# A change to a kernel

A Trainium2 kernel in raw Bass. Each change is traced through the code before it is run; then its result is given, and at the end why.

## The inputs

From the reference program:

~~~python
kernel_name = 'mk_pixart_resid_d2_seqx_r8_7837e1'
~~~

The reference program's inputs, by name, type and shape:

~~~text
x: float32 [16, 128, 128]
cond_1024: float32 [16, 128]
ctx_1024: float32 [16, 77, 128]
L0_xcond_attn1_wq: float32 [128, 1024]
L0_xcond_attn1_wk: float32 [128, 1024]
L0_xcond_attn1_wv: float32 [128, 1024]
L0_xcond_attn1_wo: float32 [1024, 128]
L0_xcond_attn1_bo: float32 [128]
L0_xcond_attn2_wq: float32 [128, 1024]
L0_xcond_attn2_wk: float32 [128, 1024]
L0_xcond_attn2_wv: float32 [128, 1024]
L0_xcond_attn2_wo: float32 [1024, 128]
L0_xcond_attn2_bo: float32 [128]
L0_xcond_ff_w1: float32 [128, 1024]
L0_xcond_ff_b1: float32 [1024]
L0_xcond_ff_w2: float32 [512, 128]
L0_xcond_ff_b2: float32 [128]
L0_xcond_norm1_w: float32 [128, 256]
L0_xcond_norm1_b: float32 [256]
L0_xcond_norm2_w: float32 [128, 256]
L0_xcond_norm2_b: float32 [256]
L0_xcond_norm3_w: float32 [128, 256]
L0_xcond_norm3_b: float32 [256]
L0_ffn_sg: float32 [352, 128]
L0_ffn_su: float32 [352, 128]
L0_ffn_sd: float32 [128, 352]
L0_ffn_rg: float32 [7, 352, 128]
L0_ffn_ru: float32 [7, 352, 128]
L0_ffn_rd: float32 [7, 128, 352]
L0_ffn_wr: float32 [7, 128]
L0_ffn_rb: float32 [7]
L1_xcond_q_mu: float32 [1, 1, 128]
L1_xcond_q_logsig: float32 [1, 1, 128]
L1_xcond_lnkv_g: float32 [128]
L1_xcond_lnkv_b: float32 [128]
L1_xcond_lnq_g: float32 [128]
L1_xcond_lnq_b: float32 [128]
L1_xcond_lnm_g: float32 [128]
L1_xcond_lnm_b: float32 [128]
L1_xcond_lnp_g: float32 [128]
L1_xcond_lnp_b: float32 [128]
L1_xcond_wk: float32 [128, 128]
L1_xcond_bk: float32 [128]
L1_xcond_wv: float32 [128, 128]
L1_xcond_bv: float32 [128]
L1_xcond_wq: float32 [128, 128]
L1_xcond_bq: float32 [128]
L1_xcond_wu: float32 [128, 128]
L1_xcond_bu: float32 [128]
L1_xcond_w1: float32 [128, 128]
L1_xcond_b1: float32 [128]
L1_xcond_w2: float32 [128, 128]
L1_xcond_b2: float32 [128]
L1_ffn_w_gate: float32 [128, 8]
L1_ffn_b_gate: float32 [8]
L1_ffn_W1: float32 [8, 128, 512]
L1_ffn_b1: float32 [8, 512]
L1_ffn_W2: float32 [8, 512, 128]
L1_ffn_b2: float32 [8, 128]
~~~

## The kernel

This version passes the check below. Parts that the changes do not touch are left out, as marked.

~~~python
from contextlib import ExitStack
import concourse.bass as bass
from concourse import mybir
F32 = mybir.dt.float32
I32 = mybir.dt.int32
ALU = mybir.AluOpType
ACT = mybir.ActivationFunctionType
X = mybir.AxisListType.X
P = 128
B = 16
D = 128
C = 77
H = 16
DH = 64
INNER = H * DH
NCH = INNER // P
QH = 4
FF = 512
EPS = 1e-5
# ... lines 20 to 22 left out
EB, FB = 8, 512
# ... lines 24 to 30 left out
FILL = [
# ... lines 32 to 34 left out
    (("v2_0",), ("q1_0", "k2_0")),
    (("h3T",), ("k1_1",)),
    (("gate",), ("q1_1",)),
# ... lines 38 to 60 stand in the diff
    for i in range(-1, B + 2):
        for name, _, eng in PROJ_USES:
            if not present(i, name):
                continue
            full += 1
            done[eng] += 1
            bank = full % NBANK
            plan[i, name] = (bank, full, done[eng], last[bank])
            last[bank] = (eng, done[eng])
    return plan
def units_before(i):
    return sum(QH * (("A" in streams(j)) + ("B" in streams(j))) for j in range(-1, i))
def units(S):
    found = [(s, j) for s in "AB" for j in range(QH)]
    places = [n for n, (s, _) in enumerate(found) if s in S]
    row = [(*unit, places.index(n)) if n in places else None for n, unit in enumerate(found)]
# ... lines 77 to 79 left out
def is_iteration(i, n):
    return isinstance(i, int) and i == n
def at(i, count):
    return count(i)
def from_one(eng, sem, count):
    if not isinstance(count, int) or count >= 1:
        eng.wait_ge(sem, count)
# ... lines 87 to 98 left out
def program(nc, A, row_names, out):
    PLAN = proj_plan()
    with ExitStack() as ctx:
# ... lines 102 to 108 left out
        eye = sb("eye", P, P)
# ... lines 110 to 112 left out
        halves = sb("halves", P, B)
        cols = sb("cols", P, 24)
        rows = sb("rows", P, A["rows"].shape[0])
        x_sb = sb("x", P, B, D)
        z_all = sb("z_all", P, B, D)
# ... lines 118 to 125 left out
        mv_all = sb("mv_all", P, B, 2)
        rsq_all = sb("rsq_all", P, 3, B)
        rstd_all = sb("rstd_all", P, B)
# ... lines 129 to 131 left out
        x0b = sb1("x0b", P, B, D)
        h1T = sb1("h1T", P, B, P)
# ... lines 134 to 136 left out
        ada = sb1("ada", P, 3, 2, B)
# ... lines 138 to 153 left out
        h2T, h3T, zT = (sb1(n, P, P) for n in ("h2T", "h3T", "zT"))
# ... lines 155 to 165 left out
        S = sb("S", P, B, D)
# ... lines 167 to 194 left out
        cnt, nblk, cblk, base = (sb(n, P, EB) for n in ("cnt", "nblk", "cblk", "base"))
# ... lines 196 to 203 left out
        wo = [watt[:, a, 3, :].rearrange("p (c n) -> p c n", c=NCH) for a in range(2)]
        R = {}
# ... lines 206 to 211 left out
        bank = [ctx.enter_context(nc.psum_tensor(f"bank{n}", [P, 512], F32)) for n in range(8)]
        proj = bank[0:NBANK]
# ... lines 214 to 216 left out
        trans = [quads(t) for t in bank[5:7]]
        pvo = quads(bank[7])
        ld_x, ld_small, ld_att1, ld_att2, ld_ff, ld_ctx = (
            sem(n) for n in ("ld_x", "ld_small", "ld_att1", "ld_att2", "ld_ff", "ld_ctx"))
        ld_x_first, ld_rows, rows_added = sem("ld_x_first"), sem("ld_rows"), sem("rows_added")
        pre_dve = sem("pre_dve")
        pre_ada = sem("pre_ada")
        pre_T = sem("pre_T")
        pre_act = sem("pre_act")
        proj_full = sem("proj_full")
        emptied = {"act": sem("proj_act"), "dve": sem("proj_dve")}
        score_done, max_done, sub_done, exp_done = (
            sem(n) for n in ("score_done", "max_done", "sub_done", "exp_done"))
        row_sum_done, rden_done, norm_done, T_done, probT_ready, pv_done, o_kept = (
            sem(n) for n in ("row_sum_done", "rden_done", "norm_done", "T_done", "probT_ready", "pv_done", "o_kept"))
        gelu_done = sem("gelu_done")
        ln_step, ln_root = ({s: sem(n + s) for s in ("B", "CA")} for n in ("ln_step", "ln_root"))
        pre_rsqrt = sem("pre_rsqrt")
# ... lines 235 to 237 left out
        ld_moe, ld_slot, ld_cond, ld_moe_b, zeroed, consts_ready = (
            sem(n) for n in ("ld_moe", "ld_slot", "ld_cond", "ld_moe_b", "zeroed", "consts_ready"))
        pre_slot_full, pre_slot_done = sem("pre_slot_full"), sem("pre_slot_done")
        ctx_step, ctx_rsqrt = sem("ctx_step"), sem("ctx_rsqrt")
# ... lines 242 to 272 left out
        G = 4
# ... lines 274 to 276 left out
        NBLK = {"a": NR, "b": NB}
        RANK_BANK = {"a": 7, "b": 2}
        def first_phase_over(eng):
# ... lines 280 to 287 stand in the diff
            def load_x(first, last, sem_):
                sp.dma_start(x_sb[:, first:last, :], A["x"][first:last].rearrange("b s d -> s b d")).then_inc(sem_, 16)
            load_x(0, FIRST_TILES, ld_x_first)
            sp.dma_start(cond_t[:, :], A["cond_t"]).then_inc(ld_small, 16)
            sp.dma_start(nw[:, :, :], A["norm_w"].rearrange("n p d -> p n d")).then_inc(ld_small, 16)
            sp.dma_start(eye[:, :], A["eye"]).then_inc(ld_small, 16)
            sp.dma_start(cols[:, :], A["cols"]).then_inc(ld_small, 16)
            for j in range(3):
                sp.dma_start(watt[:, 0, j, :], A["att_w"][0, j]).then_inc(ld_att1, 16)
# ... lines 297 to 303 stand in the diff
            sp.dma_start(wo[1], A["att_wo"][1].rearrange("(c p) n -> p c n", p=P)).then_inc(ld_att2, 16)
            sp.dma_start(w1[:, :], A["ff_w1"]).then_inc(ld_ff, 16)
            sp.dma_start(w2[:, :, :], A["ff_w2"].rearrange("(c p) n -> p c n", p=P)).then_inc(ld_ff, 16)
# ... lines 307 to 312 left out
            sp.wait_ge(consts_ready, 1)
            for t, n, pad in ((rows_a, NR, A["pad_a"]), (rows_b, NB, A["pad_b"])):
                sp.dma_start(t[:, 0:D].rearrange("(n p) d -> p n d", p=P),
                             zeros[:, :].unsqueeze(1).broadcast_to([P, n, D])).then_inc(zeroed, 16)
# ... lines 317 to 320 left out
            def load(x, src, m, u):
                from_one(sp, xT_done[x], m - NSLOT + 1)
                from_one(sp, meta_kept[x], m - NSLOT + 1)
                sp.dma_start(blk_x[:, u, 0:ROW], src[bass.ds(m * P, P), 0:ROW]).then_inc(blk_in[x][u], 16)
# ... lines 325 to 348 left out
            for g in range(G):
                sp.wait_ge(out_ready, g + 1)
                sp.dma_start(out[4 * g:4 * g + 4].rearrange("b s d -> s b d"),
                             x_sb[:, 4 * g:4 * g + 4, :]).then_inc(out_sem, 16)
            sp.wait_ge(out_sem, 16 * G)
        @block.tensor
        def _(pe):
            pe.wait_ge(ld_small, 16 * N_SMALL)
            for n in range(3):
                for j in range(2):
                    mm = pe.matmul(proj[0][:, (2 * n + j) * B:(2 * n + j + 1) * B], nw[:, n, j * D:(j + 1) * D],
                                   cond_t[:, :], start=True, stop=True)
            mm.then_inc(pre_ada, 1)
            def turns(first, last):
# ... lines 363 to 372 stand in the diff
            def use(i, name):
                bank, _, _, free = PLAN[i, name]
                if free is not None:
                    pe.wait_ge(emptied[free[0]], at(i, lambda j: PLAN[j, name][3][1]))
                return proj[bank]
            def qk_proj(i, name, w, src, half, n):
                t = use(i, name)
                for c in range(4):
                    mm = pe.matmul(t[:, c * n:(c + 1) * n], w[:, (4 * half + c) * P:(4 * half + c + 1) * P], src,
                                   start=True, stop=True)
                mm.then_inc(proj_full, 1)
            def v_proj(i, name, w, src, half, n):
                t = use(i, name)
                pe.matmul(t[0:n, :], src, w[:, half * 512:(half + 1) * 512],
                          start=True, stop=True).then_inc(proj_full, 1)
            def turn(i, name, src):
                pe.transpose(use(i, name)[:, 0:P], src[:, :], eye[:, :]).then_inc(proj_full, 1)
            def o_proj(i, name, s, w):
# ... lines 391 to 393 left out
                mm.then_inc(proj_full, 1)
            def score_pair(i, u, s, j):
                q, k, n, first = (q1T, k1T, P, 0) if s == "A" else (q2T, k2T, C, C * ((i - 1) % 2))
                if not (units_before(i) + u < 2):
                    pe.wait_ge(sub_done, at(i, lambda t: units_before(t) + u))
                for h in range(QH):
                    for r in range(2):
                        p = slice(DH * r, DH * r + DH)
                        mm = pe.matmul(score[(u + r) % 2][:, h, 0:n], q[p, 4 * (j // 2) + h, :],
                                       k[p, 4 * (j // 2) + h, first:first + n], start=True, stop=True)
                        if h == QH - 1:
                            mm.then_inc(score_done, 1)
# ... lines 406 to 413 stand in the diff
                    mm = pe.transpose(trans[u % 2][0:n, h, :], expd[:, u % 2, h, 0:n], eye[:, :])
                mm.then_inc(T_done, 1)
            def pv_pair(i, u, s, j):
                n, v = (P, v1) if s == "A" else (C, v2)
                pe.wait_ge(probT_ready, at(i, lambda t: units_before(t) + u + 1))
                if not (units_before(i) + u < 2):
                    pe.wait_ge(o_kept, at(i, lambda t: (units_before(t) + u - 1) // 2))
# ... lines 421 to 425 left out
            def emptied_by(i, name, ago=0):
                eng = [e for n, _, e in PROJ_USES if n == name][0]
                pe.wait_ge(emptied[eng], at(i, lambda j: PLAN[j - ago, name][2]))
            def fill(i, name):
                half = int(name[-1]) if name[-1] in "01" and "_" in name else 0
                if name.startswith("k2"):
# ... lines 432 to 438 left out
                    mm.then_inc(proj_full, 1)
                if name.startswith("v2"):
                    v_proj(i, name, wv[1], ctxT[:, (i - 1) * C:i * C], half, C)
                if name.startswith("q2"):
                    emptied_by(i, "h2T")
                    qk_proj(i, name, wq[1], h2T[:, :], half, P)
# ... lines 445 to 461 stand in the diff
                if name == "h3T":
                    pe.wait_ge(z_ready["B"], i - 1)
                    turn(i, name, zB)
# ... lines 465 to 471 stand in the diff
                    qk_proj(i, name, w1[:, 0:FF], h3T[:, :], 0, P)
                if name == "ffout":
                    t = use(i, name)
                    emptied_by(i, "lin")
                    for c in range(FF // P):
                        mm = pe.matmul(t[:, 0:D], glu[:, c, :], w2[:, c, :], start=(c == 0), stop=(c == FF // P - 1))
                    mm.then_inc(proj_full, 1)
                if name == "zT":
                    pe.wait_ge(z_ready["C"], i - 1)
                    turn(i, name, zC)
                if name == "logit":
                    t = use(i, name)
                    emptied_by(i, "zT")
                    pe.matmul(t[:, 0:EA], zT[:, :], wr[:, :], start=True, stop=True).then_inc(proj_full, 1)
            def iteration(i, S):
                unit = units(S)
                for k in range(N_STEPS):
# ... lines 489 to 501 left out
                    if unit(k - 2) and unit(k - 2)[1] % 2:
                        s, j, u = unit(k - 2)
                        if j == 1:
                            emptied_by(i, *((last_of(i - 1, "v1"), 1) if s == "A" else (last_of(i, "v2"), 0)))
                        pv_pair(i, u, s, j)
            def rank_sums(x, n_exp):
                pe.wait_ge(hot_ready[x], 1)
                pe.wait_ge(ld_moe, 48)
                src = hot[:, 0:n_exp, :].rearrange("p e t -> p (e t)")
                w = n_exp * B
                t = bank[RANK_BANK[x]]
# ... lines 513 to 527 stand in the diff
            pe.wait_ge(ld_slot, 48)
            uses = [0]
# ... lines 530 to 532 left out
                return bank[(uses[0] - 1) % 7]
            def flat(t, g):
# ... lines 535 to 541 stand in the diff
            for stage, (w, src, rowsn) in enumerate(((wks, xinT, P), (wvs, xinT, P), (wqTs, kkT, P))):
                for g in range(G):
                    t = slot_bank()
                    pe.wait_ge(pre_slot_done, (g + 1) if src is xinT else G + g + 1)
                    pe.matmul(t[0:rowsn, 0:4 * C], w, flat(src, g), start=True, stop=True).then_inc(pre_slot_full, 1)
# ... lines 547 to 721 left out
        @block.scalar
        def _(act):
# ... lines 724 to 736 stand in the diff
            turned(0, 1)
            def empty(i, name, dst, src=None, **kw):
                bank = PLAN[i, name][0]
                act.wait_ge(proj_full, at(i, lambda j: PLAN[j, name][1]))
                act.activation(dst, src(proj[bank]), kw.pop("f", ACT.Copy), **kw).then_inc(emptied["act"], 1)
# ... lines 742 to 745 left out
            def modulated(i, name, dst, norm, b):
                empty(i, name, dst[:, :], lambda t: t[:, 0:P], f=ACT.Identity,
                      bias=ada[:, norm, 1, bass.ds(b, 1)], scale=ada[:, norm, 0, bass.ds(b, 1)])
            def fill(i, name):
                half = int(name[-1]) if "_" in name else 0
                wide, head8 = slice(4 * half, 4 * half + 4), slice(8 * half, 8 * half + 8)
                if name[:2] == "k2":
                    some = K2_CHUNKS[half]
                    empty(i, name, k2T[:, some[0]:some[-1] + 1, :],
                          lambda t: t[:, 0:len(some) * 2 * C].rearrange("p (c n) -> p c n", n=2 * C))
                if name[:2] in ("q1", "k1", "q2"):
                    empty(i, name, {"q1": q1T, "k1": k1T, "q2": q2T}[name[:2]][:, wide, :], lambda t: chunks(t, P))
# ... lines 758 to 763 stand in the diff
                    modulated(i, name, h3T, 2, i - 2)
                if name == "zT":
                    empty(i, name, zT[:, :], lambda t: t[:, 0:P])
            def iteration(i, S):
                unit = units(S)
                for k in range(N_STEPS):
# ... lines 770 to 772 left out
                    if k == AT["gelu"] and "C" in S:
                        act.wait_ge(emptied["dve"], at(i, lambda j: PLAN[j, "gate"][2]))
                        act.activation(gact[:, :, :], gpre[:, :, :], ACT.Gelu).then_inc(gelu_done, 1)
                    if unit(k - 2):
                        s, _, u = unit(k - 2)
                        n = P if s == "A" else C
                        act.wait_ge(T_done, at(i, lambda t: units_before(t) + u + 1))
                        act.activation(probT[0:n, u % 2, :, :], trans[u % 2][0:n, :, :], ACT.Copy).then_inc(probT_ready, 1)
                    if unit(k):
                        s, _, u = unit(k)
                        n = P if s == "A" else C
                        act.wait_ge(sub_done, at(i, lambda t: units_before(t) + u + 1))
                        act.activation(expd[:, u % 2, :, 0:n], shifted[:, u % 2, :, 0:n], ACT.Exp,
                                       scale=DH ** -0.5).then_inc(exp_done, 1)
# ... lines 787 to 789 left out
                    if unit(k - 2) and unit(k - 2)[1] % 2:
                        s, j, u = unit(k - 2)
                        act.wait_ge(pv_done, at(i, lambda t: (units_before(t) + u + 1) // 2))
                        act.activation(oT[s][:, 4 * (j // 2):4 * (j // 2) + 4, :], pvo[:, :, :], ACT.Copy).then_inc(o_kept, 1)
# ... lines 794 to 800 stand in the diff
            seen = [0]
            def from_slot_bank(dst, view, f=ACT.Copy, **kw):
# ... lines 803 to 805 left out
                act.activation(dst, view(t), f, **kw).then_inc(pre_slot_done, 1)
# ... lines 807 to 858 left out
            def normed(lane, stat, count, ready, src=S, dst=zs, groups=2):
                act.wait_ge(stat, count)
                for b in tiles(lane)[:4 * groups]:
                    ins = act.activation(dst[:, b, 0:D], src[:, b, :], ACT.Identity, scale=rstd_all[:, b:b + 1],
                                         bias=nbias[:, b:b + 1])
# ... lines 864 to 869 left out
            def slot_exps(it, lane):
                act.wait_ge(nmax_ready, it * 2 + lane + 1)
                for g in LANES[lane]:
                    for n in range(4):
                        b = 4 * g + n
                        ins = act.activation(att[:, b, :], quads(bank[2 * g + 1])[0:C, n, :], ACT.Exp,
                                             bias=nmax[0:C, b:b + 1], accum_out=esum[0:C, b:b + 1])
# ... lines 877 to 880 left out
            def slot_gelu(it, lane):
                for g in LANES[lane]:
                    act.wait_ge(hid_done, it * G + g + 1)
                    act.activation(group_of(hid, g), bank[2 * g + 1][:, :], ACT.Gelu, bias=sb1_).then_inc(hid_ready, 1)
# ... lines 885 to 912 left out
        def _(dve):
            count, roots = [0], [0]
            def step(ins):
                count[0] += 1
# ... lines 917 to 985 stand in the diff
            adaP = proj[0][:, 0:6 * B].rearrange("p (n j b) -> p n j b", n=3, j=2)
            for n in range(3):
                dve.tensor_scalar(ada[:, n, 0, :], adaP[:, n, 0, :], cols[:, 2 * n:2 * n + 1], 1.0, ALU.add, ALU.add)
# ... lines 989 to 997 stand in the diff
                dve.wait_ge(proj_full, at(i, lambda j: PLAN[j, name][1]))
            def stand():
                dve.sem_inc(fence, 1)
            def variances(key, b, parts, between=None):
                stand()
                for n, src, _, _ in parts:
                    ins = dve.bn_stats(st[n][:, :], src)
# ... lines 1005 to 1015 left out
                dve.tensor_scalar(rsq[:, 0, c], mv[:, c, 1], EPS, None, ALU.add).then_inc(ln_step[key], 1)
            def normed_parts(key, b, parts):
                dve.wait_ge(ln_root[key], b + 1)
                stand()
                for n, src, dst, ready in parts:
                    dve.tensor_scalar(dst[:, :], src, mv[:, n, 0:1], rstd[:, n:n + 1],
                                      ALU.subtract, ALU.mult).then_inc(ready, 1)
            def residual(i, name, dst, rest):
                filled(i, name)
                dve.tensor_tensor(dst, bank_of(i, name)[:, 0:D], rest, ALU.add).then_inc(emptied["dve"], 1)
                dve.wait_ge(emptied["dve"], at(i, lambda j: PLAN[j, name][2]))
            def tile(t, b):
                return t[:, bass.ds(b, 1), :].rearrange("p a d -> p (a d)")
            def softmax_in(i, s, u):
                n = P if s == "A" else C
                s_in = score[u % 2][:, :, 0:n]
                dve.wait_ge(score_done, at(i, lambda t: units_before(t) + u + 1))
                dve.tensor_reduce(smax[:, u % 2, :], s_in, X, ALU.max).then_inc(max_done, 1)
                dve.wait_ge(max_done, at(i, lambda t: units_before(t) + u + 1))
                dve.tensor_tensor(shifted[:, u % 2, :, 0:n], s_in, smax[:, u % 2, :].unsqueeze(2).broadcast_to([P, QH, n]),
                                  ALU.subtract).then_inc(sub_done, 1)
            def softmax_sums(i, s, u):
                n = P if s == "A" else C
                dve.wait_ge(exp_done, at(i, lambda t: units_before(t) + u + 1))
                dve.tensor_reduce(row_sum[:, u % 2, :], expd[:, u % 2, :, 0:n], X, ALU.add).then_inc(row_sum_done, 1)
                dve.wait_ge(row_sum_done, at(i, lambda t: units_before(t) + u + 1))
                if not (units_before(i) + u < 2):
                    dve.wait_ge(norm_done, at(i, lambda t: units_before(t) + u - 1))
                dve.reciprocal(rden[:, u % 2, :], row_sum[:, u % 2, :]).then_inc(rden_done, 1)
            def iteration(i, S):
# ... lines 1046 to 1053 stand in the diff
                        softmax_sums(i, unit(k - 1)[0], unit(k - 1)[2])
                    if k == AT["wo2"] and "C" in S:
                        dve.wait_ge(xab_ready, c + 1)
                        residual(i, "wo2", xb[:, :], tile(x0b, c))
# ... lines 1058 to 1060 left out
                    if k == AT["gate"] and "C" in S:
                        filled(i, "gate")
                        dve.tensor_tensor(gpre[:, :, :], bank_of(i, "gate")[:, :].rearrange("p (c n) -> p c n", c=4),
                                          cols[:, 10:14].unsqueeze(2).broadcast_to([P, 4, P]),
                                          ALU.add).then_inc(emptied["dve"], 1)
                    if k == AT["glu"] and "C" in S:
                        filled(i, "lin")
                        dve.wait_ge(gelu_done, c + 1)
                        for n in range(FF // P):
                            ins = dve.scalar_tensor_tensor(glu[:, n, :], bank_of(i, "lin")[:, n * P:(n + 1) * P],
                                                           cols[:, 6 + n:7 + n], gact[:, n, :], ALU.add, ALU.mult)
                        ins.then_inc(emptied["dve"], 1)
# ... lines 1073 to 1080 stand in the diff
                            dve.wait_ge(xbx_ready, c + 1)
                            residual(i, "ffout", tile(x_sb, c), xbx[:, :])
                            dve.wait_ge(z_kept, c + 1)
                            parts = [(0, tile(x_sb, c), zC, z_ready["C"])] + parts
# ... lines 1085 to 1087 left out
                        elif unit(k - 1):
                            softmax_sums(i, unit(k - 1)[0], unit(k - 1)[2])
                    if k == AT["logit"] and "C" in S:
# ... lines 1091 to 1096 stand in the diff
                done, at_step = rt_step[x], [0]
                def link(ins):
                    at_step[0] += 1
                    ins.then_inc(done, 1)
                    dve.wait_ge(done, at_step[0])
# ... lines 1102 to 1206 left out
            def measured(at_, lane, src):
                last = tiles(lane)[-1]
# ... lines 1209 to 1234 left out
            def scaled(at_, lane, src, scale, shift):
                def centred():
                    for b in tiles(lane):
                        ins = dve.scalar_tensor_tensor(S[:, b, :], src[:, b, :], mv_all[:, b, 0:1], scale, ALU.subtract, ALU.mult)
# ... lines 1239 to 1242 left out
                for b in tiles(lane):
                    ins = dve.scalar_tensor_tensor(S[:, b, :], S[:, b, :], rstd_all[:, b:b + 1], shift, ALU.mult, ALU.add)
# ... lines 1245 to 1269 left out
            def updates(at_, it, lane):
                for g in LANES[lane]:
# ... lines 1272 to 1277 left out
                    for n in range(4):
                        b = 4 * g + n
                        ins = dve.scalar_tensor_tensor(S[:, b, :], bank[2 * g + n // 2][:, (n % 2) * (D + 1):(n % 2) * (D + 1) + D],
# ... lines 1281 to 1352 left out
            dve.tensor_tensor(logits[:, :, :], bank[1][:, 0:B * EB].rearrange("p (b e) -> p b e", b=B),
                              R["b_gate"].unsqueeze(1).broadcast_to([P, B, EB]), ALU.add).then_inc(fin_step, 1)
# ... lines 1355 to 1370 left out
            for g in range(G):
                dve.wait_ge(came_back[g], 32)
                for b in range(4 * g, 4 * g + 4):
                    ins = dve.scalar_tensor_tensor(x_sb[:, b, :], picked[:, b, 0, :], wgt1[:, b:b + 1], x_sb[:, b, :],
# ... lines 1375 to 1377 left out
        def _(pool):
            pool.memset(ones[:, :], 1.0)
            pool.memset(halves[:, :], -0.5)
            pool.memset(zeros[:, :], 0.0).then_inc(consts_ready, 1)
            pool.sem_inc(z_kept, 1)
            def tile(t, b):
                return t[:, bass.ds(b, 1), :].rearrange("p a d -> p (a d)")
            def norm_root(key, b, first, last):
# ... lines 1386 to 1391 stand in the diff
                    if unit(k - 1):
                        s, _, u = unit(k - 1)
                        n = P if s == "A" else C
                        e = expd[:, u % 2, :, 0:n]
                        pool.wait_ge(rden_done, at(i, lambda t: units_before(t) + u + 1))
                        pool.tensor_tensor(e, e, rden[:, u % 2, :].unsqueeze(2).broadcast_to([P, QH, n]),
                                           ALU.mult).then_inc(norm_done, 1)
                    if "C" in S and k == AT["wo2"]:
                        norm_root("B", i - 2, 2, 3)
                    if k == AT["sums"] and S & set("AC"):
# ... lines 1402 to 1426 stand in the diff
                pool.wait_ge(zeroed, 64)
                pool.wait_ge(routed[x], 1)
                for b in range(B):
                    for k, slots in enumerate(picks):
                        pool.indirect_dma_start(dst, bass.IndirectOffsetOnAxis(ap=slots[:, b:b + 1], axis=0),
                                                sent[k][:, b, 0:ROW], None).then_inc(scattered[x], 16)
            def stand():
                pool.sem_inc(fence_pool, 1)
            def send_back(x, dst):
                def step(q, u):
                    n = NSLOT * q + u
                    m, r = n + 2, (u + 2) % NSLOT
                    if exists(m, NBLK[x]):
                        pool.wait_ge(blk_in[x][r], 16 * (q + 1 + (u + 2) // NSLOT))
                        stand()
                        pool.tensor_copy(meta[:, bass.ds(m, 1), :].rearrange("p a n -> p (a n)"),
                                         blk_x[:, r, D:ROW]).then_inc(meta_kept[x], 1)
                    m, r = n - 1, (u - 1) % NSLOT
                    if exists(m, NBLK[x]):
                        pool.wait_ge(meta_kept[x], m + 1)
                        from_one(pool, returned[x][r], 16 * (q - (u == 0)))
                        stand()
                        pool.tensor_copy(dest[:, r:r + 1], meta[:, bass.ds(m, 1), 0:1].rearrange("p a n -> p (a n)")).then_inc(
                            dest_ready[x], 1)
                        pool.wait_ge(dest_ready[x], m + 1)
                        pool.wait_ge(y_ready[x], m + 1)
                        stand()
                        pool.indirect_dma_start(dst, bass.IndirectOffsetOnAxis(ap=dest[:, r:r + 1], axis=0),
                                                blk_y[:, r, :], None).then_inc(returned[x][r], 16)
# ... lines 1456 to 1467 left out
            for g in range(G):
                ins = pool.tensor_tensor(group(cb2, g), group(cb2, g), R["b2"].unsqueeze(1).broadcast_to([P, 4, D]), ALU.add)
# ... lines 1470 to 1568 left out
~~~

## The check

Each version is built for the chip and then run in the instruction-level simulator with its race detector on. The run must end, and the outputs must be finite and agree with the reference within bounds. A version can fail by a data race, a semaphore race, a deadlock, NaN or inf, wrong values, a read of memory that it has not written, or a refusal by the build. The simulator fills memory that was never written with NaN and refuses most reads of bytes that still belong to an earlier tile.

## Change 1, to the kernel above

~~~diff
--- before.py
+++ after.py
@@ -38,23 +38,27 @@
     ((), ("lin",)),
     (("wo1", "ffout"), ("k2_2", "v1_0")),
     (("k1_0",), ()),
-    (("zT",), ("v1_1", "logit")),
+    (("zT",), ("v1_1", "logit", "hT")),
 ]
 AT = {"wo2": 2, "gate": 5, "gelu": 6, "glu": 6, "sums": 8, "logit": 9}
 STREAM = {n: s for s, names in (("A", "wo1"), ("B", "k2_0 k2_1 k2_2 h2T q2_0 q2_1 v2_0 v2_1"),
                                 ("C", "wo2 h3T gate lin ffout zT logit"),
-                                ("N", "q1_0 q1_1 k1_0 k1_1 v1_0 v1_1")) for n in names.split()}
+                                ("X", "hT"), ("N", "q1_0 q1_1 k1_0 k1_1 v1_0 v1_1")) for n in names.split()}
 ON_DVE = ("gate", "lin", "ffout", "logit", "wo1", "wo2")
 K2_EARLY = {n: int(k < 7) for k, parts in enumerate(FILL) for part in parts for n in part if n[:2] == "k2"}
 PROJ_USES = [(n, STREAM[n], "dve" if n in ON_DVE else "act") for parts in FILL for part in parts for n in part]
 NBANK = 3
-RSQRT_STEPS = 11
+FIRST_TILES = 2
+X_GROUPS = [(first, min(first + 4, B)) for first in range(FIRST_TILES, B, 4)]
+MOMENTS_0, CENTRE_0, MOMENTS_1, CENTRE_1 = 4, 5, 6, 7
 LN_STEPS = 3
 def streams(i):
     return {s for s, b in (("A", i), ("B", i - 1), ("C", i - 2), ("N", i + 1)) if 0 <= b < B}
 def present(i, name):
     if name[:2] == "k2":
         return i % 2 == K2_EARLY[name] and "B" in streams(i + 1 - K2_EARLY[name])
+    if name == "hT":
+        return i in range(len(X_GROUPS))
     return STREAM[name] in streams(i)
 def proj_plan():
     full, done, last, plan = 0, {"act": 0, "dve": 0}, [None] * NBANK, {}
@@ -280,8 +284,10 @@
             eng.wait_ge(emptied["dve"], PLAN[B + 1, "logit"][2])
             eng.wait_ge(z_kept, B + 1)
         N_SMALL = 4
-        FIRST_TILES = 4
-        PRE_Z1, PRE_ADA, PRE_ALL = 6, 7, 13
+        NORM_STEPS = 4
+        PRE_Z1, PRE_ADA = 2 * NORM_STEPS, 2 * NORM_STEPS + 1
+        def x_normed(g):
+            return PRE_ADA + 2 * NORM_STEPS * (g + 1)
         block = ctx.enter_context(nc.Block())
         @block.sync
         def _(sp):
@@ -297,7 +303,7 @@
             load_x(FIRST_TILES, B, ld_x)
             sp.dma_start(rows[:, :], A["rows"].partition_broadcast(P)).then_inc(ld_rows, 16)
             sp.dma_start(ctx_n[:, :, :], A["ctx"].rearrange("b c d -> c b d")).then_inc(ld_ctx, 16)
-            sp.dma_start(wo[0], A["att_wo"][0].rearrange("(c p) n -> p c n", p=P)).then_inc(ld_att1, 16)
+            sp.dma_start(wo[0], A["att_wo"][0].rearrange("(c p) n -> p c n", p=P)).then_inc(ld_rows, 16)
             sp.dma_start(wr[:, :], A["wr_t"]).then_inc(ld_rows, 16)
             for j in range(3):
                 sp.dma_start(watt[:, 1, j, :], A["att_w"][1, j]).then_inc(ld_att2, 16)
@@ -363,10 +369,10 @@
                 for g in range(first, last):
                     from_one(pe, pre_act, g - 1)
                     for n in range(4):
-                        if 1 <= g <= 4:
+                        if g >= 1:
                             mm = pe.transpose(trans[g % 2][:, n, 0:C], ctx_n[:, 4 * (g - 1) + n, :], eye[0:C, 0:C])
-                        else:
-                            mm = pe.transpose(trans[g % 2][:, n, :], z_all[:, 4 * max(g - 4, 0) + n, :], eye[:, :])
+                        elif n < FIRST_TILES:
+                            mm = pe.transpose(trans[g % 2][:, n, :], z_all[:, n, :], eye[:, :])
                     mm.then_inc(pre_T, 1)
             pe.wait_ge(pre_dve, PRE_Z1)
             turns(0, 1)
@@ -406,8 +412,6 @@
             def prob_turn(i, u, s):
                 n = P if s == "A" else C
                 pe.wait_ge(norm_done, at(i, lambda t: units_before(t) + u + 1))
-                if is_iteration(i, 1) and u == 0:
-                    pe.wait_ge(pre_act, 8)
                 if not (units_before(i) + u < 2):
                     pe.wait_ge(probT_ready, at(i, lambda t: units_before(t) + u - 1))
                 for h in range(QH):
@@ -445,17 +449,28 @@
                 if name.startswith("q1"):
                     if i == -1:
                         pe.wait_ge(pre_act, 1)
+                    if i + 1 in [first for first, _ in X_GROUPS]:
+                        emptied_by([first for first, _ in X_GROUPS].index(i + 1), "hT")
                     qk_proj(i, name, wq[0], h1T[:, i + 1, :], half, P)
                 if name.startswith("k1"):
                     qk_proj(i, name, wk[0], h1T[:, i + 1, :], half, P)
                 if name.startswith("v1"):
                     v_proj(i, name, wv[0], h1T[:, i + 1, :], half, P)
                 if name == "wo1":
+                    if i == 0:
+                        pe.wait_ge(ld_rows, 48)
                     pe.wait_ge(o_kept, at(i, lambda t: units_before(t) // 2 + QH // 2))
                     o_proj(i, name, "A", wo[0])
                 if name == "wo2":
                     pe.wait_ge(o_kept, at(i, lambda t: units_before(t) // 2))
                     o_proj(i, name, "B", wo[1])
+                if name == "hT":
+                    first, last = X_GROUPS[i]
+                    t = use(i, name)
+                    pe.wait_ge(pre_dve, x_normed(i))
+                    for b in range(first, last):
+                        mm = pe.transpose(t[:, (b - first) * P:(b - first + 1) * P], z_all[:, b, :], eye[:, :])
+                    mm.then_inc(proj_full, 1)
                 if name == "h2T":
                     pe.wait_ge(z_ready["A"], i)
                     turn(i, name, zA)
@@ -465,7 +480,6 @@
                 if name == "gate":
                     if is_iteration(i, 2):
                         pe.wait_ge(ld_ff, 32)
-                        pe.wait_ge(ld_rows, 32)
                     emptied_by(i, "h3T")
                     qk_proj(i, name, w1[:, FF:2 * FF], h3T[:, :], 0, P)
                 if name == "lin":
@@ -513,15 +527,12 @@
                 pe.matmul(t[:, 0:w], tri[:, :], src, start=True, stop=True)
                 mm = pe.matmul(t[:, P:P + w], ones[:, :], src, start=True, stop=True)
                 mm.then_inc(rank_done[x], 1)
-            pe.wait_ge(ld_att1, 64)
+            pe.wait_ge(ld_att1, 48)
             iteration(-1, streams(-1))
             pe.wait_ge(ld_ctx, 16)
             turns(1, 5)
             pe.wait_ge(pre_act, 5)
             iteration(0, streams(0))
-            pe.wait_ge(pre_dve, PRE_ALL)
-            pe.wait_ge(probT_ready, units_before(1))
-            turns(5, 8)
             for i in range(1, B + 2):
                 iteration(i, streams(i))
             first_phase_over(pe)
@@ -535,7 +546,7 @@
                 return t[:, 4 * g:4 * g + 4, :].rearrange("p b c -> p (b c)")
             for g in range(G):
                 t = slot_bank()
-                pe.wait_ge(ctx_step, 3)
+                pe.wait_ge(ctx_step, 4 * G)
                 for n in range(4):
                     mm = pe.transpose(t[:, n * C:(n + 1) * C], ctx_n[:, 4 * g + n, :], eye[0:C, 0:C])
                 mm.then_inc(pre_slot_full, 1)
@@ -724,13 +735,12 @@
             def turned(first, last):
                 for g in range(first, last):
                     act.wait_ge(pre_T, g + 1)
-                    if 1 <= g <= 4:
+                    if g >= 1:
                         ins = act.activation(ctxT[:, 4 * (g - 1) * C:4 * g * C].rearrange("p (n c) -> p n c", n=4),
                                              trans[g % 2][:, :, 0:C], ACT.Copy)
                     else:
-                        for n in range(4):
-                            b = 4 * max(g - 4, 0) + n
-                            ins = act.activation(h1T[:, b, :], trans[g % 2][:, n, :], ACT.Identity,
+                        for b in range(FIRST_TILES):
+                            ins = act.activation(h1T[:, b, :], trans[g % 2][:, b, :], ACT.Identity,
                                                  bias=ada[:, 0, 1, b:b + 1], scale=ada[:, 0, 0, b:b + 1])
                     ins.then_inc(pre_act, 1)
             act.wait_ge(pre_dve, PRE_ADA)
@@ -758,6 +768,13 @@
                 if name[0] == "v":
                     v, n = (v1, P) if name[1] == "1" else (v2, C)
                     empty(i, name, v[:, head8, :], lambda t: heads(t, n))
+                if name == "hT":
+                    first, last = X_GROUPS[i]
+                    act.wait_ge(proj_full, PLAN[i, name][1])
+                    for b in range(first, last):
+                        ins = act.activation(h1T[:, b, :], proj[PLAN[i, name][0]][:, (b - first) * P:(b - first + 1) * P],
+                                             ACT.Identity, bias=ada[:, 0, 1, b:b + 1], scale=ada[:, 0, 0, b:b + 1])
+                    ins.then_inc(emptied["act"], 1)
                 if name == "h2T":
                     modulated(i, name, h2T, 1, i - 1)
                 if name == "h3T":
@@ -794,7 +811,6 @@
             iteration(-1, streams(-1))
             turned(1, 5)
             iteration(0, streams(0))
-            turned(5, 8)
             for i in range(1, B + 2):
                 iteration(i, streams(i))
             first_phase_over(act)
@@ -917,69 +933,68 @@
                 ins.then_inc(pre_dve, 1)
             def settle():
                 dve.wait_ge(pre_dve, count[0])
-            def rsqrt_steps(y, var, tmp, done, base, meanwhile=()):
-                v, t = tmp[:, 0, :], tmp[:, 1, :]
-                yi, vi = y.bitcast(I32), v.bitcast(I32)
-                p = tmp[:, 2, :]
-                steps = [lambda: dve.tensor_scalar(v, var, EPS, None, ALU.add),
-                         lambda: dve.tensor_scalar(yi, vi, 1, None, ALU.logical_shift_right),
-                         lambda: dve.tensor_scalar(yi, yi, -1, 0x5F3759DF, ALU.mult, ALU.add),
-                         lambda: dve.tensor_tensor(t, y, y, ALU.mult),
-                         lambda: dve.tensor_tensor(t, t, v, ALU.mult),
-                         lambda: dve.scalar_tensor_tensor(y, t, -3.0, y, ALU.add, ALU.mult),
-                         lambda: dve.tensor_tensor(t, y, y, ALU.mult),
-                         lambda: dve.tensor_tensor(t, t, v, ALU.mult),
-                         lambda: dve.tensor_scalar(p, t, -3.0 / 256.0, 10.0 / 64.0, ALU.mult, ALU.add),
-                         lambda: dve.tensor_tensor(p, p, t, ALU.mult),
-                         lambda: dve.scalar_tensor_tensor(y, p, -15.0 / 16.0, y, ALU.add, ALU.mult)]
-                assert len(steps) == RSQRT_STEPS
-                other = iter(meanwhile)
-                for n, ins in enumerate(steps):
-                    ins().then_inc(done, 1)
-                    next(other, None)
-                    dve.wait_ge(done, base + n + 1)
-                if meanwhile:
-                    stand()
-                    for _ in other:
-                        pass
-            def norm_tiles(src, dst, first, last):
-                some = range(first, last)
-                for b in some:
+            def moments(src, first, last):
+                for b in range(first, last):
                     ins = dve.bn_stats(st_all[:, b, :], src[:, b, :])
                 step(ins)
                 settle()
-                for b in some:
+                for b in range(first, last):
                     ins = dve.bn_aggr(mv_all[:, b, :], st_all[:, b, :])
                 step(ins)
                 settle()
-                rsqrt_steps(rstd_all[:, first:last], mv_all[:, first:last, 1], rsq_all[:, :, first:last], pre_rsqrt,
-                            RSQRT_STEPS * roots[0])
+                step(dve.tensor_scalar(rsq_all[:, 0, first:last], mv_all[:, first:last, 1], EPS, None, ALU.add))
+            def centre(src, dst, first, last):
                 roots[0] += 1
-                for b in some:
+                dve.wait_ge(pre_rsqrt, roots[0])
+                for b in range(first, last):
                     ins = dve.tensor_scalar(dst[:, b, :], src[:, b, :], mv_all[:, b, 0:1], rstd_all[:, b:b + 1],
                                             ALU.subtract, ALU.mult)
                 step(ins)
-                settle()
-            def norm_x(first, last):
-                norm_tiles(x_sb, x0b, first, last)
-                norm_tiles(x0b, z_all, first, last)
-            def norm_context():
-                dve.wait_ge(pre_T, 5)
-                for b in range(B):
+            def context_moments(g):
+                if g == 0:
+                    dve.wait_ge(pre_T, 5)
+                some = range(4 * g, 4 * g + 4)
+                for b in some:
                     ins = dve.bn_stats(st_all[0:C, b, :], ctx_n[:, b, :])
                 ins.then_inc(ctx_step, 1)
-                dve.wait_ge(ctx_step, 1)
-                for b in range(B):
+                dve.wait_ge(ctx_step, 4 * g + 1)
+                for b in some:
                     ins = dve.bn_aggr(mv_all[0:C, b, :], st_all[0:C, b, :])
                 ins.then_inc(ctx_step, 1)
-                dve.wait_ge(ctx_step, 2)
-                rsqrt_steps(rstd_all[0:C, :], mv_all[0:C, :, 1], rsq_all[0:C], ctx_rsqrt, 0)
-                for b in range(B):
+                dve.wait_ge(ctx_step, 4 * g + 2)
+                dve.tensor_scalar(rsq_all[0:C, 0, 4 * g:4 * g + 4], mv_all[0:C, 4 * g:4 * g + 4, 1], EPS, None,
+                                  ALU.add).then_inc(ctx_step, 1)
+            def context_centre(g):
+                dve.wait_ge(ctx_rsqrt, g + 1)
+                for b in range(4 * g, 4 * g + 4):
                     ins = dve.tensor_scalar(ctx_n[:, b, :], ctx_n[:, b, :], mv_all[0:C, b, 0:1], rstd_all[0:C, b:b + 1],
                                             ALU.subtract, ALU.mult)
                 ins.then_inc(ctx_step, 1)
+            def early_norms(i, k):
+                if i in range(len(X_GROUPS)):
+                    first, last = X_GROUPS[i]
+                    if i == 0 and k == MOMENTS_0:
+                        dve.wait_ge(ld_x, 16)
+                    if k == MOMENTS_0:
+                        moments(x_sb, first, last)
+                    if k == CENTRE_0:
+                        centre(x_sb, x0b, first, last)
+                    if k == MOMENTS_1:
+                        settle()
+                        moments(x0b, first, last)
+                    if k == CENTRE_1:
+                        centre(x0b, z_all, first, last)
+                g = i - len(X_GROUPS)
+                if g in range(G):
+                    if k == MOMENTS_0:
+                        context_moments(g)
+                    if k == CENTRE_0:
+                        context_centre(g)
             dve.wait_ge(ld_x_first, 16)
-            norm_x(0, FIRST_TILES)
+            for src, dst in ((x_sb, x0b), (x0b, z_all)):
+                moments(src, 0, FIRST_TILES)
+                centre(src, dst, 0, FIRST_TILES)
+                settle()
             assert count[0] == PRE_Z1
             dve.wait_ge(ld_small, 16 * N_SMALL)
             dve.wait_ge(pre_ada, 1)
@@ -989,9 +1004,6 @@
                 ins = dve.tensor_scalar(ada[:, n, 1, :], adaP[:, n, 1, :], cols[:, 2 * n + 1:2 * n + 2], None, ALU.add)
             step(ins)
             assert count[0] == PRE_ADA
-            dve.wait_ge(ld_x, 16)
-            norm_x(FIRST_TILES, B)
-            assert count[0] == PRE_ALL
             def bank_of(i, name):
                 return proj[PLAN[i, name][0]]
             def filled(i, name):
@@ -1046,8 +1058,6 @@
                 unit = units(S)
                 c = i - 2
                 for k in range(N_STEPS):
-                    if is_iteration(i, B) and k == 0:
-                        norm_context()
                     if unit(k):
                         softmax_in(i, unit(k)[0], unit(k)[2])
                     if unit(k - 1) and k != AT["sums"]:
@@ -1073,8 +1083,10 @@
                     if k == AT["sums"]:
                         parts = []
                         if "A" in S:
-                            if i <= 1:
-                                dve.wait_ge(rows_added, i + 1)
+                            if i == 0:
+                                dve.wait_ge(rows_added, 1)
+                            if i in [first for first, _ in X_GROUPS]:
+                                dve.wait_ge(rows_added, 3 + 2 * [first for first, _ in X_GROUPS].index(i))
                             residual(i, "wo1", xa[:, :], tile(x0b, i))
                             parts += [(1, xa[:, :], zA, z_ready["A"])]
                         if "C" in S:
@@ -1091,6 +1103,7 @@
                         filled(i, "logit")
                         dve.tensor_tensor(tile(logits, c)[:, 0:EA], bank_of(i, "logit")[:, 0:EA], R["rb"],
                                           ALU.add).then_inc(emptied["dve"], 1)
+                    early_norms(i, k)
             for i in range(-1, B + 2):
                 iteration(i, streams(i))
             def routing(x, n_exp, picks, table, n_blk):
@@ -1386,6 +1399,28 @@
                 pool.wait_ge(ln_step[key], LN_STEPS * b + 3)
                 pool.tensor_tensor(rstd[:, first:last], rsq[:, 0, first:last], halves[:, first:last],
                                    ALU.pow).then_inc(ln_root[key], 1)
+            def early_root(n, first, last):
+                before = (PRE_ADA if n >= 2 else 0) + NORM_STEPS * (n - 2 if n >= 2 else n)
+                pool.wait_ge(pre_dve, before + 3)
+                pool.tensor_tensor(rstd_all[:, first:last], rsq_all[:, 0, first:last], halves[:, first:last],
+                                   ALU.pow).then_inc(pre_rsqrt, 1)
+            def add_row(t, first, last, row):
+                pool.tensor_tensor(t[:, first:last, :], t[:, first:last, :],
+                                   R[row].unsqueeze(1).broadcast_to([P, last - first, D]), ALU.add).then_inc(rows_added, 1)
+            def early_norms(i, k):
+                if i in range(len(X_GROUPS)) and k in (MOMENTS_0, MOMENTS_1):
+                    early_root(2 + 2 * i + (k == MOMENTS_1), *X_GROUPS[i])
+                g = i - len(X_GROUPS)
+                if g in range(G) and k == MOMENTS_0:
+                    pool.wait_ge(ctx_step, 4 * g + 3)
+                    pool.tensor_tensor(rstd_all[0:C, 4 * g:4 * g + 4], rsq_all[0:C, 0, 4 * g:4 * g + 4],
+                                       halves[0:C, 4 * g:4 * g + 4], ALU.pow).then_inc(ctx_rsqrt, 1)
+                if i - 1 in range(len(X_GROUPS)):
+                    if k == CENTRE_0:
+                        pool.wait_ge(pre_dve, x_normed(i - 1))
+                        add_row(x0b, *X_GROUPS[i - 1], "bo1")
+                    if k == CENTRE_1:
+                        add_row(x_sb, *X_GROUPS[i - 1], "ffb2")
             def iteration(i, S):
                 unit = units(S)
                 for k in range(N_STEPS):
@@ -1402,25 +1437,26 @@
                         norm_root("CA", i, 0 if "C" in S else 1, 2 if "A" in S else 1)
                     if "C" in S and k == AT["wo2"] + 1:
                         pool.wait_ge(emptied["dve"], at(i, lambda j: PLAN[j, "wo2"][2]))
+                        if i == 2:
+                            pool.wait_ge(rows_added, 2)
+                        if i - 2 in [first for first, _ in X_GROUPS]:
+                            pool.wait_ge(rows_added, 4 + 2 * [first for first, _ in X_GROUPS].index(i - 2))
                         pool.tensor_tensor(xbx[:, :], xb[:, :], tile(x_sb, i - 2), ALU.add).then_inc(xbx_ready, 1)
+                    early_norms(i, k)
                 if "A" in S:
                     pool.wait_ge(emptied["dve"], at(i, lambda j: PLAN[j, "wo1"][2]))
                     pool.tensor_tensor(tile(x0b, i), xa[:, :], R["bo2"], ALU.add).then_inc(xab_ready, 1)
                 if "C" in S:
                     pool.wait_ge(z_ready["C"], i - 1)
                     pool.tensor_copy(tile(z_all, i - 2), zC[:, :]).then_inc(z_kept, 1)
-            def add_row(t, first, last, row):
-                return pool.tensor_tensor(t[:, first:last, :], t[:, first:last, :],
-                                          R[row].unsqueeze(1).broadcast_to([P, last - first, D]), ALU.add)
+            for n in range(2):
+                early_root(n, 0, FIRST_TILES)
             iteration(-1, streams(-1))
-            pool.wait_ge(ld_rows, 32)
+            pool.wait_ge(ld_rows, 48)
             pool.wait_ge(pre_dve, PRE_Z1)
-            add_row(x0b, 0, FIRST_TILES, "bo1").then_inc(rows_added, 1)
+            add_row(x0b, 0, FIRST_TILES, "bo1")
+            add_row(x_sb, 0, FIRST_TILES, "ffb2")
             iteration(0, streams(0))
-            pool.wait_ge(pre_dve, PRE_ALL)
-            add_row(x0b, FIRST_TILES, B, "bo1").then_inc(rows_added, 1)
-            add_row(x_sb, 0, B, "ffb2").then_inc(rows_added, 1)
-            pool.wait_ge(rows_added, 3)
             for i in range(1, B + 2):
                 iteration(i, streams(i))
             def scatter(x, picks, dst):
~~~

### Trace

1. Diff in order.
- FILL gains `hT`, stream "X", with `present` true for i in 0..3. `X_GROUPS` is (2,6), (6,10), (10,14), (14,16). `RSQRT_STEPS` goes and `FIRST_TILES` is 2.
- `PRE_Z1` becomes 8 and `PRE_ADA` 9; `x_normed(g)` is 9+8(g+1).
- SP: `wo[0]` moves from `ld_att1` to `ld_rows`.
- PE: `turns` shrinks; `q1`, `wo1` and `hT` gain waits; the `pre_act` 8 and `PRE_ALL` waits leave; `ctx_step` is awaited at 16.
- ACT: a new `hT` emptying into `h1T`.
- DVE: bit-trick rsqrt is replaced by `moments`, `centre`, `context_moments` and `context_centre`, spread over iterations 0..7.
- Pool: `early_root`, `add_row` per group, context roots, and new `rows_added` waits; the self-wait on `rows_added` 3 goes.

2. DVE counts. `moments` makes three `step`s and `centre` one, so four per norm. The prologue does two norms: 8 = `PRE_Z1`; the ada step makes 9. Iteration 0 ends at 17 = `x_normed(0)`, iteration 3 at 41 = `x_normed(3)`. `early_root` waits: n=0 at 3, n=1 at 7, n=2 at 9+3=12, n=3 at 16, n=9 at 9+28+3=40. Each matches the EPS add of its own norm. `pre_rsqrt` is raised only by Pool and awaited at 1, 2, 3 and so on. The counts agree.

3. Can DVE buffers be overwritten while in use? `mv_all` is rewritten by `bn_aggr` only after `settle()`, which covers the earlier `centre`. `rstd_all` is rewritten by Pool after the next EPS add, later than the previous centre and awaited. `moments(x0b)` is preceded by `settle()`, so the `x0b` write is complete. Closed.

4. Is there a slot or wait cycle? At i=0, DVE k=4 raises 12; Pool k=4 computes the root after its unit k-1 multiply, whose `rden_done` DVE issued earlier in k=4. DVE k=5 then gets `pre_rsqrt` 3. The same holds for k=6 and 7. PE meets `hT` in the last FILL part, after DVE k=7, and nothing in DVE up to k=7 needs that fill. Pool's add at i=1 k=5 waits 17, already due in iteration 0. No cycle.

5. The `hT` transposes fill up to 4*128 = 512 fp32 columns, one whole bank of 2 KiB, within the Trainium skill's PSUM limit. `use` waits for the bank's previous emptying, ACT waits `PLAN[i,"hT"][1]`, and the last activation raises `emptied["act"]` in PROJ_USES order. At i=1 `q1_0` reads tile 2 after `emptied_by(0,"hT")`; at i=5 tile 6 waits for hT 1; at i=13 tile 14 waits for hT 3. `q1_0` precedes `k1_1`, `v1_0` and `k1_0` in FILL. Tile 1 at i=0 comes from `turned(0,1)`. Closed.

6. Row additions. `rows_added`: `x0b` first tiles 1, `x_sb` first tiles 2, group g 3+2g and 4+2g. DVE waits 1 at i=0, 3 at i=2, 5 at i=6, 9 at i=14. Pool's own read of `x_sb` waits 2 at i=2, 4 at i=4, 10 at i=16. Group adds wait for `x_normed`, so DVE has finished with both tensors. These Pool self-waits order Pool's own write of `x_sb` before its read, just as the removed `rows_added` 3 did.

7. `ld_rows` now has `rows`, `wo[0]`, `wr`: 48, awaited by PE at i=0 and by Pool. `ld_att1` keeps three loads: 48. `wr` and `wo[0]` are therefore covered before first use on PE. Removing `pre_act` 8 is matched by removing turns 5..7, and `trans` is covered by `pre_act` 5 before iteration 0.

8. Context. Group g at i=4+g raises `ctx_step` to 4g+1, +2, +3, then 4g+4; the last is 16, which PE awaits. DVE waits `pre_T` 5 before rewriting `ctx_n`. For `mv_all` tiles 14..15 at i=7, PE waited 41 in iteration 3 and DVE has since waited on later `score_done`, so the older centre is complete. `halves[0:C, 12:16]` is within B=16.

9. New operand: `early_root` reads `halves`. Writer: `pool.memset(halves[:, :], -0.5)`, with no increment of its own. After it come `pool.memset(zeros[:, :], 0.0).then_inc(consts_ready, 1)` and `pool.sem_inc(z_kept, 1)`. The next data instruction is now `early_root(0, 0, 2)`, reading `halves[:, 0:2]`. Its only wait is `pre_dve` 3. Does that wait imply the memset completed? DVE reaches 3 from `ld_x_first`, which SP issues before `consts_ready` is awaited. No printed line makes DVE or that load depend on Pool. Pool never waits on `consts_ready` before this point. So no semaphore chain leads from the memset to the read.

10. Was it ordered before? The first `norm_root` at i=0 waits `ln_step`; DVE had by then waited `rows_added` 1, raised by a Pool instruction after the memsets. That chain covered `halves`; hoisting the roots to the prologue bypasses it.

11. Does Pool order its own write and read? The read is on the same partitions, hence the same Q7 cores. The Trainium skill's GPSIMD page says completion gates what waits on a semaphore and does not hold back the next Pool instruction; its stated stale read is for a different core's partitions. It gives no promise that a same-core SBUF write has landed. The kernel treats Pool read-after-write as needing a wait: `meta_kept`, `dest_ready` and `rows_added` are each awaited by Pool itself. The intervening `zeros` memset delays the read but orders nothing by semaphore.

12. Weighing: counts, banks and progress close. The remaining exposure is `halves`, written and read on Pool with no wait between, on every schedule as far as ordering goes. If the detector accepts same-core order on Pool, nothing else stands against the version. The forecast is a data race on `halves` at the first `early_root`, with passing a substantial alternative.

Verdict before the run: it fails with a data race (chance of passing: 42 in 100).

### Result

The version failed with a data race.

~~~text
RaceCondition: Single-core race (core 0)
READ(sb_halves) without proper synchronization with prior op WRITE(sb_halves) which is Pool instruction #6, but this READ is only synchronized with Pool instructions through #4.
Prior Instruction I-11299 :  PL Memset out=[dt.float32@sb_halves_set:[[16, 128], [1, 16]]] mode=Const constant=3204448256 
Current Instruction I-11303 :  PL TensorTensor wait:S[pre_dve]>=3 out=[dt.float32@sb_rstd_all_set:[[16, 128], [1, 2]]] in=[dt.float32@sb_rsq_all_set:[[48, 128], [1, 2]], dt.float32@sb_halves_set:[[16, 128], [1, 2]]] op=AluOpType.pow  update:S[pre_rsqrt]++1
  Fi
~~~

## Trying a fix

Step 9 found this fault. `halves` in the message is its unsignalled memset, Pool instruction #6; the read is `early_root(0, 0, FIRST_TILES)`, waiting `pre_dve` 3, with Pool synchronised only through #4. A wait on `consts_ready` 1, placed before the first root, covers every later read too.

~~~diff
--- before.py
+++ after.py
@@ -1450,4 +1450,5 @@
                     pool.wait_ge(z_ready["C"], i - 1)
                     pool.tensor_copy(tile(z_all, i - 2), zC[:, :]).then_inc(z_kept, 1)
+            pool.wait_ge(consts_ready, 1)
             for n in range(2):
                 early_root(n, 0, FIRST_TILES)
~~~

The `zeros` memset follows the `halves` memset on Pool, so its completion count also covers the earlier write; all later roots come after this wait. No count changes, and Pool waits only for an instruction it has already issued, so no cycle arises. The risk is a second fault that this early stop hid, in the spread norms, the row additions or a left-out line; the printed counts agree. Chance of passing: 84 in 100.

The patched version passed the check.

The pass confirms that `consts_ready` 1 orders the `halves` memset before every `early_root` in the check, and no hidden second fault showed; the patched version was not run on a chip. The patch cures the race that the detector reports, with a completion wait. It orders slightly more than the read needs, since Pool also waits for the `zeros` memset before its first root. Every part of the change is kept.

## Why change 1 failed

The deciding rule comes from the message: program order on Pool does not count as synchronization for a read after a write. Before the change, `rows_added` 1 and then `ln_step` carried the order from Pool's memsets through DVE to `norm_root`.

Likely only the checker objects. Both operands start at partition 0, so the same Q7 core writes and reads each partition. The Trainium skill's GPSIMD page says a core starts the next instruction after finishing its share, and places the stale read on a different core. The failing version was not run on a chip.

The trace in hindsight. The forecast was right, and by the real cause. Step 9 decided it, and step 10 correctly names the chain that had covered `halves`. Its word "hoisting" is loose, for `norm_root` stays where it was and the new Pool roots replace DVE's bit-trick steps. Recounted: 4 steps per norm; 8, 9, 17 and 41; roots at 3, 7, 12, 16 and 40; `ld_rows` 48; `rows_added` up to 10; `ctx_step` 16. All agree.

The doubt in steps 11 and 12, whether the detector accepts same-core order on Pool, is settled: it does not. The pass of the patched version also supports the closed steps, for the simulator only. Step 4's place of `hT` after DVE k=7 rested partly on left-out loop lines. Step 3 is false where it says that `bn_aggr` rewrites `mv_all` only after `settle()`: `context_moments` does so after a wait on `ctx_step`, raised by a `bn_stats` that DVE issues after the last `centre`.

To carry over. When a change adds or moves a Pool read of bytes that an earlier Pool instruction wrote, check that a wait before the read covers that write, directly or through another engine, or that an explicit drain stands between them. Earlier place on the Pool queue does not satisfy this race detector.
